# A change to a kernel

A Trainium2 kernel in raw Bass. Each change is traced through the code before it is run; then its result is given, and at the end why.

## The inputs

The reference program's inputs, by name, type and shape:

~~~text
x: float32 [3125, 32]
src: int32 [100000]
dst: int32 [100000]
edge_attr_3: float32 [100000, 3]
L0_gnn_w: float32 [4, 32, 32]
L0_gnn_fc_w: float32 [1, 64]
L0_gnn_fc_b: float32 [1]
L0_gnn_bias: float32 [32]
L1_gnn_Wq: float32 [32, 32]
L1_gnn_Wk: float32 [32, 32]
L1_gnn_Wv: float32 [32, 32]
L1_gnn_Wo: float32 [32, 32]
L2_gnn_W1: float32 [64, 32, 32]
L2_gnn_R1: float32 [32, 32]
L2_gnn_b1: float32 [32]
L2_gnn_g1: float32 [32]
L2_gnn_be1: float32 [32]
L2_gnn_W2: float32 [64, 32, 32]
L2_gnn_R2: float32 [32, 32]
L2_gnn_b2: float32 [32]
L2_gnn_g2: float32 [32]
L2_gnn_be2: float32 [32]
L2_gnn_W3: float32 [64, 32, 32]
L2_gnn_R3: float32 [32, 32]
L2_gnn_b3: float32 [32]
L2_gnn_g3: float32 [32]
L2_gnn_be3: float32 [32]
L3_gnn_Wq: float32 [4, 32, 32]
L3_gnn_Wk: float32 [4, 32, 32]
L3_gnn_Wv: float32 [4, 32, 32]
L3_gnn_Wout: float32 [32, 32]
~~~

## The kernel

This version passes the check below. Parts that the changes do not touch are left out, as marked.

~~~python
import concourse.bass as bass
from concourse import mybir
from contextlib import ExitStack
FP = mybir.dt.float32
BF = mybir.dt.bfloat16
I32 = mybir.dt.int32
U8 = mybir.dt.uint8
ALU = mybir.AluOpType
ACT = mybir.ActivationFunctionType
AX = mybir.AxisListType
P = 128
NODES = 3125
EDGES = 100000
F = 32
H = 4
NT = (NODES + P - 1) // P
# ... lines 17 to 21 left out
R = 8
MAXBLOCKS = (EDGES + R * NODES) // R
G = (MAXBLOCKS + P - 1) // P
NB = G * P
# ... lines 26 to 30 left out
class Chain:
    def __init__(self, eng, sem):
        self.eng, self.sem, self.n = eng, sem, 0
    def __call__(self, ins):
        ins.then_inc(self.sem, 1)
        self.n += 1
        self.eng.wait_ge(self.sem, self.n)
    def add(self, ins):
        ins.then_inc(self.sem, 1)
        self.n += 1
    def sync(self):
        self.eng.wait_ge(self.sem, self.n)
def build(nc, A, out, D, upto=99):
    ctx = ExitStack()
    with ctx:
        def sb(name, shape, dt=FP):
            return ctx.enter_context(nc.sbuf_tensor(name, shape, dt))
        def sem(name):
            return ctx.enter_context(nc.semaphore(name))
        bank = [ctx.enter_context(nc.psum_tensor(f"bank{i}", [P, 512], FP)) for i in range(8)]
        ident = sb("ident", [P, P])
        identb = sb("identb", [P, P], BF)
        iota_i = sb("iota_i", [P, P], I32)
        iota_b = sb("iota_b", [P, P], BF)
        below = sb("below", [P, P])
        above = sb("above", [P, P])
# ... lines 57 to 60 left out
        def carve(n, dt=FP, parts=P):
            k = n if dt in (FP, I32) else (n + 1) // 2
# ... lines 63 to 65 left out
        key_i = [carve(ET, I32, EP) for _ in range(2)]
# ... lines 67 to 70 left out
        tmp_i = carve(ET, I32, EP)
# ... lines 72 to 74 left out
        def carve2(n, dt=FP, parts=P):
            k = n if dt in (FP, I32) else (n + 1) // 2
# ... lines 77 to 90 left out
        pos_st = [sb(f"pos_st{u}", [EP, 2, EB], I32) for u in range(2)]
# ... lines 92 to 95 left out
        nblk_i = sb("nblk_i", [P, NT], I32)
        start = [sb(f"start{k}", [P, NT]) for k in range(2)]
        start_i = [sb(f"start_i{k}", [P, NT], I32) for k in range(2)]
        last_i = [sb(f"last_i{k}", [P, NT], I32) for k in range(2)]
        tot = sb("tot", [P, NT])
        zero = sb("zero", [P, 512])
# ... lines 102 to 104 left out
        s_load = sem("s_load"); s_const = sem("s_const"); s_pool = sem("s_pool")
        s_dve = sem("s_dve"); s_gate = sem("s_gate")
        s_fill = sem("s_fill"); s_filled = sem("s_filled"); s_keys = sem("s_keys")
        s_oh = sem("s_oh"); s_hist = sem("s_hist"); s_histall = sem("s_histall")
        s_nblk = sem("s_nblk"); s_prefix = sem("s_prefix"); s_start = sem("s_start")
        s_base0 = sem("s_base0"); s_flag = sem("s_flag")
        s_oh2 = sem("s_oh2"); s_T = sem("s_T"); s_ohT = sem("s_ohT"); s_key = sem("s_key")
        s_cp = [sem(f"s_cp{k}") for k in range(2)]; s_acc = [sem(f"s_acc{k}") for k in range(2)]
        s_look = sem("s_look"); s_rank = sem("s_rank"); s_pick = sem("s_pick"); s_bl = sem("s_bl"); s_pay = sem("s_pay")
        s_pos = sem("s_pos"); s_sc = [sem(f"s_sc{u}") for u in range(2)]
# ... lines 115 to 123 left out
        comb = sb("comb", [P, G * 32])
        fill0 = comb[:, 0:1024]
        lnm = sb("lnm", [P, NT])
# ... lines 127 to 145 stand in the diff
        w3 = sb("w3", [F, 3, H * F]); w3T = sb("w3T", [F, 3, H * F]); wout = sb("wout", [F, F])
        wqk = sb("wqk", [F, H * F]); wvo = sb("wvo", [F, H * F]); wvocat = sb("wvocat", [P, F])
        cw = sb("cw", [P, 16, F]); cr = sb("cr", [F, 3, F]); cb = sb("cb", [F, 9])
        sel = sb("sel", [H, 2, P]); sel_i = sb("sel_i", [H, 2, P], I32)
        mask = sb("mask", [P, P // R, 16]); mask_i = comb[:, 1024:1024 + 2 * P].bitcast(I32).rearrange("p (b k) -> p b k", b=P // R)
        prt_i = sb("prt_i", [P, 1], I32); prt_f = sb("prt_f", [P, 1])
# ... lines 152 to 167 left out
        m12 = [fill_all[:, u * 2048:(u + 1) * 2048].rearrange("p (j c) -> p j c", j=R) for u in range(2)]
# ... lines 169 to 174 left out
        bn = sb("bn", [F, 8])
        NW = 26
        s_slread = sem("s_slread"); s_yn = sem("s_yn")
# ... lines 178 to 184 stand in the diff
        s_tp = sem("s_tp"); s_tc = sem("s_tc"); s_tabr = sem("s_tabr"); s_tabw = sem("s_tabw")
        s_stage = sem("s_stage"); s_rows = [[sem(f"s_rows{l}_{u}") for u in range(2)] for l in range(6)]
        s_prod = sem("s_prod"); s_raw = sem("s_raw"); s_scored = sem("s_scored"); s_bmax = sem("s_bmax"); s_dif = sem("s_dif")
        s_exp = sem("s_exp"); s_ev = sem("s_ev"); s_den = sem("s_den"); s_wv = sem("s_wv"); s_part = sem("s_part")
        s_partT = sem("s_partT"); s_penr = sem("s_penr"); s_carry = sem("s_carry"); s_runmax = sem("s_runmax")
        s_dd = sem("s_dd"); s_ww = sem("s_ww"); s_w0 = sem("s_w0"); s_wx = sem("s_wx"); s_wE = sem("s_wE")
        s_den1 = sem("s_den1"); s_denS = sem("s_denS"); s_num1 = sem("s_num1"); s_numS = sem("s_numS")
        s_back = sem("s_back"); s_outst = sem("s_outst"); s_outw = [sem(f"s_outw{u}") for u in range(2)]
        s_comb = sem("s_comb"); s_norm = sem("s_norm"); s_aT = sem("s_aT"); s_aTc = sem("s_aTc"); s_fin = sem("s_fin")
        s_xb = sem("s_xb"); s_b12 = sem("s_b12"); s_m12 = sem("s_m12"); s_tb = sem("s_tb"); s_tsb = sem("s_tsb")
        s_msg = sem("s_msg"); s_agg = sem("s_agg"); s_y = sem("s_y"); s_yc = sem("s_yc"); s_bnv = sem("s_bnv"); s_bns = sem("s_bns")
        s_xT = sem("s_xT"); s_xTp = sem("s_xTp"); s_cw = sem("s_cw"); s_cwuse = sem("s_cwuse"); s_xout = sem("s_xout"); s_done = sem("s_done")
        CH = [(c, min(4, NT - c)) for c in range(0, NT, 4)]
        NCH = len(CH)
        ATT = {0: 0, 1: 1, 5: 2}
        CONV = {2: 0, 3: 1, 4: 2}
        TABF = {0: 36, 1: 64, 2: F, 3: F, 4: F, 5: F}
# ... lines 202 to 207 stand in the diff
            body(0, 0, 0)
            with eng.Fori(0, (G - 1) // 2) as i:
                body(2 * i + 1, 1, i)
                body(2 * i + 2, 0, i + 1)
        def batches(eng, body):
            body(0, 0)
            body(1, 1)
            with eng.Fori(1, SORTS // 2) as i:
# ... lines 216 to 219 left out
        def _(sp):
            n = 0
            for k, name in enumerate(("src", "dst")):
                sp.dma_start(key_i[k], A[name].rearrange("(p t) -> p t", p=EP)).then_inc(s_load, 16)
            with nc.allow_non_contiguous_dma(reason="single columns of a few small vectors"):
                W = []
                W.append(sp.dma_start(x[:, 0:NT - 1, :], A["x"][0:(NT - 1) * P, :].rearrange("(t p) f -> p t f", p=P)))
                W.append(sp.dma_start(w0[:, :, :], A["L0_gnn_w"].rearrange("h f o -> f h o")))
                W.append(sp.dma_start(w0cat[:, :], A["L0_gnn_w"].rearrange("h f o -> (h f) o")))
                W.append(sp.dma_start(fcw[:, :, :], A["L0_gnn_fc_w"].rearrange("a (s o) -> a s o", s=2).to_broadcast([F, 2, F])))
                W.append(sp.dma_start(fcb[:, :], A["L0_gnn_fc_b"].rearrange("(a b) -> a b", b=1).to_broadcast([P, 1])))
                W.append(sp.dma_start(bias0[:, :], A["L0_gnn_bias"].rearrange("(a b) -> a b", a=1).to_broadcast([P, F])))
                for i, name in enumerate(("Wk", "Wv", "Wq")):
                    W.append(sp.dma_start(wkvq[:, i * F:(i + 1) * F], A["L1_gnn_" + name]))
                W.append(sp.dma_start(wo[:, :], A["L1_gnn_Wo"]))
                for i, name in enumerate(("Wq", "Wk", "Wv")):
                    W.append(sp.dma_start(w3[:, i, :].rearrange("f (h o) -> f h o", h=H), A["L3_gnn_" + name].rearrange("h f o -> f h o")))
                W.append(sp.dma_start(wout[:, :], A["L3_gnn_Wout"]))
                for i in range(3):
                    W.append(sp.dma_start(cr[:, i, :], A[f"L2_gnn_R{i + 1}"]))
                    for j, name in enumerate(("b", "g", "be")):
                        W.append(sp.dma_start(cb[:, 3 * i + j:3 * i + j + 1], A[f"L2_gnn_{name}{i + 1}"].rearrange("(c a) -> c a", a=1)))
# ... lines 242 to 245 left out
                sp.dma_start(x[0:LASTN, NT - 1, :], A["x"][(NT - 1) * P:NODES, :]).then_inc(s_xl, 16)
            sp.dma_start(attr, A["edge_attr_3"].rearrange("(p t) c -> p (t c)", p=EP)).then_inc(s_load, 16)
            sp.wait_ge(s_fill, 4)
            sp.dma_start(D["slots0"].rearrange("(g c) a -> g (c a)", g=G), comb[0:G, 0:1024]).then_inc(s_filled, 16)
            sp.dma_start(D["slots1"].rearrange("(g c) a -> g (c a)", g=G), fill[0:G, :, :].rearrange("p c a -> p (c a)")).then_inc(s_filled, 16)
            for k in range(2):
                sp.dma_start(D[f"flags{k}"].rearrange("(g c) a -> g (c a)", g=G), zero[0:G, 0:P]).then_inc(s_filled, 16)
# ... lines 253 to 255 left out
            def load_groups(k):
                sp.dma_start(flg[:, :], D[f"flags{k}"].rearrange("(g p) a -> g (p a)", p=P)).then_inc(s_slots, 16)
                w = 4 if k else 1
                sp.dma_start(comb[:, 0:G * R * w].rearrange("p (g c) -> p g c", g=G),
# ... lines 260 to 269 stand in the diff
                rowsrc = (tab[:, 0:NT * f].rearrange("p (t c) -> p t c", c=f) if l in (0, 1) else h[:, :, :])
                sp.dma_start(D[f"tab{l}"][0:NT * P, :].rearrange("(t p) c -> p t c", p=P), rowsrc).then_inc(s_tabw, 16)
# ... lines 272 to 278 stand in the diff
                src = out_st if l in ATT else cout
                def store(g, u, o):
# ... lines 281 to 287 stand in the diff
            for l in range(LAYERS):
                if l < 2:
                    if l:
                        sp.wait_ge(s_done, 1)
                    load_groups(l)
                if l in CONV:
# ... lines 294 to 299 stand in the diff
            sp.dma_start(out[0:(NT - 1) * P, :].rearrange("(t p) f -> p t f", p=P), x[:, 0:NT - 1, :]).then_inc(s_xout, 16)
            sp.dma_start(out[(NT - 1) * P:NODES, :], x[0:LASTN, NT - 1, :]).then_inc(s_xout, 16)
            sp.wait_ge(s_xout, 32)
        @block.gpsimd
        def _(pool):
            c = Chain(pool, s_pool)
            c.add(nc.gpsimd.memset(ident[:, :], 0.0))
            c.add(nc.gpsimd.memset(below[:, :], 1.0))
            c.add(nc.gpsimd.memset(above[:, :], 1.0))
            c.add(nc.gpsimd.memset(ones[:, :], 1.0))
            c(nc.gpsimd.iota(iota_i[:, :], pattern=[[1, P]], base=0, channel_multiplier=0))
            nc.gpsimd.affine_select(out=ident[:, :], in_=ident[:, :], compare_op=ALU.not_equal, fill=1.0, base=0,
# ... lines 312 to 314 left out
            nc.gpsimd.affine_select(out=above[:, :], in_=above[:, :], compare_op=ALU.is_gt, fill=0.0, base=0,
# ... lines 316 to 320 left out
            nc.gpsimd.iota(prt_i[:, :], pattern=[[0, 1]], base=0, channel_multiplier=1).then_inc(s_const, 1)
# ... lines 322 to 331 left out
            for k in range(2):
                for t in range(NT):
                    n = P if t < NT - 1 else LASTN
                    pool.indirect_dma_start(
                        out=D[f"flags{k}"], out_offset=bass.IndirectOffsetOnAxis(ap=start_i[k][0:n, t:t + 1], axis=0),
                        in_=ones[0:n, 0:1], in_offset=None).then_inc(s_flag, 16)
            def scatter(g, u):
                gates[0] = g
                gate((s_pos, g + 1))
                for j in range(EB):
                    pool.indirect_dma_start(
                        out=D["slots1"], out_offset=bass.IndirectOffsetOnAxis(ap=pos_st[u][:, 1, j:j + 1], axis=0),
                        in_=pay_st[u][:, j, :], in_offset=None).then_inc(s_sc[u], 16)
                    pool.indirect_dma_start(
# ... lines 346 to 369 stand in the diff
                if l == 1:
                    pool.wait_ge(s_slread, 1)
                w = PF[l] + H if l in ATT else F
                for t in range(NT):
                    pool.indirect_dma_start(
                        out=comb[:, t * w:(t + 1) * w], out_offset=None, in_=D[f"blk{l}"],
                        in_offset=bass.IndirectOffsetOnAxis(ap=last_i[0 if l == 0 else 1][:, t:t + 1], axis=0)).then_inc(s_comb, 16)
        @block.vector
        def _(dve):
# ... lines 379 to 383 left out
            v.memset(zero[:, :], 0.0).then_inc(s_fill, 1)
            dve.wait_ge(s_const, 8)
            c.add(v.tensor_copy(identb[:, :], ident[:, :]))
            c.add(v.tensor_copy(iota_b[:, :], iota_i[:, :]))
            c(v.memset(onesb[:, :], 1.0))
            v.memset(x[:, NT - 1, :], 0.0).then_inc(s_xpad, 1)
            c.add(v.memset(eps[:, :], EPS))
# ... lines 391 to 396 stand in the diff
            dve.wait_ge(s_w, 16 * NW)
            for i in range(2):
                c(v.tensor_tensor(wtmp[:, :, :], w0[:, :, :], fcw[:, i:i + 1, :].to_broadcast([F, H, F]), ALU.mult))
# ... lines 400 to 411 left out
            def onehots(g, u, done):
                for k in range(2):
                    v.tensor_tensor(ohlo[k][u], iota_b[0:EP, None, :].to_broadcast([EP, EB, P]),
                                    lo_b[k][:, bass.ds(g * EB, EB)].unsqueeze(2).to_broadcast([EP, EB, P]),
                                    ALU.is_equal).then_inc(done, 1)
                    v.tensor_tensor(ohhi[k][u], iota_b[0:EP, None, 0:NT].to_broadcast([EP, EB, NT]),
                                    hi_b[k][:, bass.ds(g * EB, EB)].unsqueeze(2).to_broadcast([EP, EB, NT]),
                                    ALU.is_equal).then_inc(done, 1)
            def count(g, u):
                if not (isinstance(g, int) and g < 2):
# ... lines 422 to 425 left out
            for k in range(2):
# ... lines 427 to 435 left out
                c(v.tensor_tensor(start[k][:, :], start[k][:, :], tot[:, :], ALU.subtract))
# ... lines 437 to 443 left out
            def columns(g, u):
                onehots(g, u, s_oh2)
                for k in range(2):
                    v.tensor_copy(lo_st[u][:, k, :], lo_b[k][:, bass.ds(g * EB, EB)]).then_inc(s_oh2, 1)
                    v.tensor_scalar(hi_st[u][:, k, :], hi_b[k][:, bass.ds(g * EB, EB)], 128.0, None, ALU.mult).then_inc(s_oh2, 1)
                    v.tensor_copy(keys_st[u][:, k, :], key_f[k][:, bass.ds(g * EB, EB)]).then_inc(s_oh2, 1)
            def positions(g, u):
                dve.wait_ge(s_key, g + 1)
                for k in range(2):
                    for j in range(EB):
                        v.scalar_tensor_tensor(junk[:, k * EB + j, :], keyrow[k][j], keys_st[u][:, k, j:j + 1],
                                               below[0:EP, 0:EP], ALU.is_equal, ALU.mult,
# ... lines 456 to 463 left out
                if not (isinstance(g, int) and g < 2):
                    dve.wait_ge(s_sc[u], (g - u) * (EB * 16))
                v.tensor_copy(pay_st[u][:, :, :], payload[:, bass.ds(g * EB, EB), :]).then_inc(s_pay, 1)
                v.tensor_copy(srt_st[u][:, :], key_f[1][:, bass.ds(g * EB, EB)]).then_inc(s_pay, 1)
# ... lines 468 to 475 left out
            with dve.Fori(1, SORTS // 2) as i:
# ... lines 477 to 487 left out
            c(v.reciprocal(rcnt[:, :], rcnt[:, :]))
            dve.wait_ge(s_xl, 16)
# ... lines 490 to 501 stand in the diff
                c(v.tensor_scalar(valid[:, :, :], slot, float(DUMMY), None, ALU.is_lt))
                c(v.tensor_scalar(pen[:, :, :], valid[:, :, :], -1.0, BIG, ALU.add, ALU.mult))
                if k:
                    for n, (j, fld) in enumerate((j, fld) for j in range(R) for fld in range(4)):
                        dve.wait_ge(s_slT, n + 1)
                        dst = idx_c[:, 0:G, j] if fld == 0 else attr_c[:, fld - 1, :, j]
                        v.tensor_copy(dst, bank[4 + n % 2][:, 0:G]).then_inc(s_slc, 1)
                    dve.wait_ge(s_slc, 32)
# ... lines 510 to 515 left out
                        for kk in range(4):
                            c(v.tensor_scalar(line, a, -1.0, 1.0 + kk, ALU.mult, ALU.add))
                            c(v.scalar_tensor_tensor(hats[:, :, d, kk], a, 1.0 - kk, line, ALU.add, ALU.min))
# ... lines 519 to 525 stand in the diff
                c(v.tensor_reduce(lnm[:, :], x[:, :, :], AX.X, ALU.add))
                c(v.tensor_scalar(lnm[:, :], lnm[:, :], 1.0 / F, None, ALU.mult))
                c(v.tensor_tensor(cx, x[:, :, :], lnm[:, :].unsqueeze(2).to_broadcast([P, NT, F]), ALU.subtract))
# ... lines 529 to 533 left out
                c(v.tensor_tensor(cx, cx, lns[:, :].unsqueeze(2).to_broadcast([P, NT, F]), ALU.mult))
# ... lines 535 to 540 left out
            def node_tables(l):
                a, f, q, w = ATT[l], TABF[l], QF[l], WAYS[l]
# ... lines 543 to 557 left out
                        v.tensor_copy(qt[:, t:t + m, F:], ps[:, :, F:]).then_inc(s_tc, 1)
                dve.wait_ge(s_tc, 2 * NCH * (a + 1))
                c.sync()
# ... lines 561 to 571 stand in the diff
                    dve.wait_ge(s_stage, l * (G + 2))
                for u in range(2):
                    stage(l, u, u)
# ... lines 575 to 582 stand in the diff
                        v.scalar_tensor_tensor(sc_[:, :, :], dif[:, :, :], 0.2, dif[:, :, :], ALU.mult, ALU.max).then_inc(s_raw, 1)
                    elif l == 1:
                        pr = prod[:, 0:R * F].rearrange("p (r c) -> p r c", c=F)
                        v.tensor_tensor(pr, X[:, :, 0:F], Q.unsqueeze(1).to_broadcast([P, R, F]), ALU.mult).then_inc(s_prod, 1)
                        dve.wait_ge(s_prod, n)
                        v.tensor_reduce(sc_[:, :, :].rearrange("p r h -> p (r h)"), prod[:, 0:R * F].rearrange("p (a c) -> p a c", c=F // H), AX.X, ALU.add).then_inc(s_raw, 1)
                    else:
                        pr = prod[:, :].rearrange("p (r h c) -> p r h c", h=H, c=F)
                        v.tensor_tensor(pr, X.unsqueeze(2).to_broadcast([P, R, H, F]),
                                        Q.rearrange("p (h c) -> p h c", h=H).unsqueeze(1).to_broadcast([P, R, H, F]), ALU.mult).then_inc(s_prod, 1)
# ... lines 593 to 595 left out
                    v.tensor_tensor(sc_[:, :, :], sc_[:, :, :], pen[:, bass.ds(g, 1), :].rearrange("p a r -> p (a r)").unsqueeze(2).to_broadcast([P, R, H]), ALU.add).then_inc(s_scored, 1)
                    dve.wait_ge(s_scored, n)
                    if not (isinstance(g, int) and g == 0 and a == 0):
# ... lines 599 to 601 left out
                    v.tensor_tensor(dif[:, :, :], sc_[:, :, :], stat[:, H:2 * H].unsqueeze(1).to_broadcast([P, R, H]), ALU.subtract).then_inc(s_dif, 1)
                def weigh(g, u):
                    n = a * G + g + 1
                    dve.wait_ge(s_exp, n)
                    v.tensor_tensor(ex[:, :, :], ex[:, :, :], valid[:, bass.ds(g, 1), :].rearrange("p a r -> p (a r)").unsqueeze(2).to_broadcast([P, R, H]), ALU.mult).then_inc(s_ev, 1)
                    dve.wait_ge(s_ev, n)
                    v.tensor_reduce(stat[:, 0:H], ex[:, :, :].rearrange("p r h -> p h r"), AX.X, ALU.add).then_inc(s_den, 1)
                def sums(g, u):
                    n = a * G + g + 1
                    X = rows[u][:, 0:R * f].rearrange("p (r c) -> p r c", c=f)
                    if l == 1:
                        pr = prod[:, 0:R * F].rearrange("p (r h c) -> p r h c", h=H, c=F // H)
                        v.tensor_tensor(pr, X[:, :, F:2 * F].rearrange("p r (h c) -> p r h c", h=H),
                                        ex[:, :, :].unsqueeze(3).to_broadcast([P, R, H, F // H]), ALU.mult).then_inc(s_wv, 1)
                        dve.wait_ge(s_wv, n)
                        v.tensor_reduce(part[:, 0:F], prod[:, 0:R * F].rearrange("p (r c) -> p c r", c=F), AX.X, ALU.add).then_inc(s_part, 1)
                    else:
                        pr = prod[:, :].rearrange("p (r h c) -> p r h c", h=H, c=F)
                        v.tensor_tensor(pr, X[:, :, 0:F].unsqueeze(2).to_broadcast([P, R, H, F]),
                                        ex[:, :, :].unsqueeze(3).to_broadcast([P, R, H, F]), ALU.mult).then_inc(s_wv, 1)
# ... lines 622 to 625 left out
                def carry_max(g):
                    n = a * G + g + 1
                    sm = same[0:H, bass.ds(g * P, P)]
# ... lines 629 to 635 left out
                    v.tensor_tensor(dd[:, 0, :], bank[1][0:H, P:2 * P], runmax[:, 1:P + 1], ALU.subtract).then_inc(s_dd, 1)
                    v.tensor_tensor(dd[:, 1, :], runmax[:, 0:P], runmax[:, 1:P + 1], ALU.subtract).then_inc(s_dd, 1)
                    dve.wait_ge(s_dd, 3 * n - 1)
                    v.tensor_scalar(dd[:, 1, :], dd[:, 1, :], 0.0, None, ALU.min).then_inc(s_dd, 1)
                def carry_den(g, u):
                    n = a * G + g + 1
                    sm = same[0:H, bass.ds(g * P, P)]
# ... lines 643 to 656 left out
                def body(g, u, o):
                    scores(g, u, o)
                    carry_max(g - 1)
                    weigh(g, u)
                    carry_den(g - 1, 1 - u)
                    sums(g, u)
                    carry_num(g - 1, 1 - u)
# ... lines 664 to 672 left out
            def attention_nodes(l):
# ... lines 674 to 680 left out
                for hh in range(H):
                    m = pf // H
                    v.tensor_tensor(cm[:, :, hh * m:(hh + 1) * m], cm[:, :, hh * m:(hh + 1) * m],
                                    cm[:, :, pf + hh:pf + hh + 1].to_broadcast([P, NT, m]), ALU.mult).then_inc(s_norm, 1)
# ... lines 685 to 689 left out
                if l == 0:
                    v.tensor_tensor(x[:, :, :], x[:, :, :], bias0[:, None, :].to_broadcast([P, NT, F]), ALU.add).then_inc(s_done, 1)
# ... lines 692 to 694 left out
            def convolution(l):
                q = CONV[l]
                dve.wait_ge(s_stage, l * (G + 2))
# ... lines 698 to 700 left out
                def body(g, u, o):
                    n = q * G + g + 1
                    X = rows[u][:, 0:R * F].rearrange("p (j c) -> p j c", c=F)
                    hat = hats[:, bass.ds(g * R, R), :, :]
                    if not (isinstance(g, int) and g < 2 and q == 0):
                        dve.wait_ge(s_tb, n - 2)
                    v.tensor_tensor(b12[:, :, :].rearrange("p j (b a) -> p j b a", b=4),
                                    hat[:, :, 2, :].unsqueeze(3).to_broadcast([P, R, 4, 4]),
                                    hat[:, :, 1, :].unsqueeze(2).to_broadcast([P, R, 4, 4]), ALU.mult).then_inc(s_b12, 1)
                    dve.wait_ge(s_b12, n)
                    v.tensor_tensor(m12[u].rearrange("p j (b k) -> p j b k", k=16), b12[:, :, :].unsqueeze(2).to_broadcast([P, R, P // R, 16]),
                                    mask[:, :, :].unsqueeze(1).to_broadcast([P, R, P // R, 16]), ALU.mult).then_inc(s_m12, 1)
                    dve.wait_ge(s_rows[l][u], (o + 1) * (R * 16))
                    v.tensor_tensor(xb[u], X.unsqueeze(2).to_broadcast([P, R, 4, F]),
                                    hat[:, :, 0, :].unsqueeze(3).to_broadcast([P, R, 4, F]), ALU.mult).then_inc(s_xb, 1)
                    dve.wait_ge(s_xb, n)
                    stage(l, g + 2, u)
                    if not (isinstance(g, int) and g < 2):
                        scan(g - 2, u)
                def scan(g, u):
                    n = q * G + g + 1
                    dve.wait_ge(s_msg, n)
# ... lines 723 to 736 left out
            def conv_nodes(l):
# ... lines 738 to 741 left out
                v.tensor_tensor(cm, cm, rcnt[:, :].unsqueeze(2).to_broadcast([P, NT, F]), ALU.mult).then_inc(s_yn, 1)
# ... lines 743 to 752 left out
                v.tensor_scalar(var, var, 1.0 / NODES, None, ALU.mult).then_inc(s_bnv, 1)
# ... lines 754 to 765 left out
            for l in range(LAYERS):
# ... lines 767 to 772 left out
                if l in ATT:
# ... lines 774 to 780 left out
        def _(pe):
            mm = nc.tensor.matmul
            pe.wait_ge(s_fill, 4)
            for k in range(2):
                mm(hist[k], zero[:, 0:P], zero[:, 0:NT], start=True, stop=False)
            def count(g, u):
                pe.wait_ge(s_oh, 4 * g + 4)
                for k in range(2):
                    for j in range(EB):
                        last = mm(hist[k], ohlo[k][u][:, j, :], ohhi[k][u][:, j, :], start=False, stop=False)
                last.then_inc(s_hist, 1)
            batches(pe, count)
            for k in range(2):
                mm(hist[k], zero[:, 0:P], zero[:, 0:NT], start=False, stop=True).then_inc(s_histall, 1)
            for k in range(2):
# ... lines 796 to 798 left out
                mm(bank[3][:, 0:NT], above[:, :], nblk[k][:, :], start=True, stop=True)
                mm(bank[3][:, NT:2 * NT], ones[:, :], nblk[k][:, :], start=True, stop=True).then_inc(s_prefix, 1)
            pe.wait_ge(s_start, 2)
            for k in range(2):
                mm(hist[k], ident[:, :], start[k][:, :], start=True, stop=True).then_inc(s_acc[k], 1)
            def rank(g, u):
                first = isinstance(g, int) and g == 0
                pe.wait_ge(s_oh2, 10 * g + 10)
                for k in range(2):
                    if k or not first:
# ... lines 809 to 812 left out
                for j in range(EB):
                    for k in range(2):
                        pe.wait_ge(s_cp[k], EB * g + j + 1)
                        mm(hist[k], ohlo[k][u][:, j, :], ohhi[k][u][:, j, :], start=False, stop=True,
                           skip_group_check=True).then_inc(s_acc[k], 1)
                if not first:
                    pe.wait_ge(s_pick, 2 * g)
                for k in range(2):
                    pe.wait_ge(s_ohT, 2 * g + k + 1)
                    for j in range(EB):
                        last = mm(look[k][:, j, :], ohloT[k][:, j, :], base_sb[k][:, j, :], start=True, stop=True)
                    last.then_inc(s_look, 1)
                if not first:
                    pe.wait_ge(s_rank, 16 * g)
                for k in range(2):
                    for j in range(EB):
                        lo = lo_st[u][:, k, j:j + 1].to_broadcast([EP, EP])
                        hi = hi_st[u][:, k, j:j + 1].to_broadcast([EP, EP])
                        mm(keyrow[k][j], lo, identb[0:EP, 0:EP], start=True, stop=False)
                        last = mm(keyrow[k][j], hi, identb[0:EP, 0:EP], start=False, stop=True)
                last.then_inc(s_key, 1)
            batches(pe, rank)
            tr = nc.tensor.transpose
            def bank_ours(i):
                mm(bank[i][0:F, 0:1], zero[:, 0:F], zero[:, 0:1], start=True, stop=True)
            pe.wait_ge(s_wT, 3)
            pe.wait_ge(s_rank, 16 * SORTS)
            for hh in range(H):
                one = slice(hh * F, (hh + 1) * F)
                mm(bank[3][0:F, hh * F:(hh + 1) * F], w3T[:, 0, one], w3T[:, 1, one], start=True, stop=True)
                last = mm(bank[3][0:F, P + hh * F:P + (hh + 1) * F], w3T[:, 2, one], wout[:, :], start=True, stop=True)
            last.then_inc(s_wp, 1)
            def prepare(k):
# ... lines 846 to 854 stand in the diff
                        if n >= 2:
                            pe.wait_ge(s_slc, n - 1)
                        view = fill_all[0:G, j * 512:(j + 1) * 512].rearrange("g (s c) -> g s c", c=4)
                        tr(bank[4 + n % 2][:, 0:G], view[:, :, fld], ident[0:G, 0:G]).then_inc(s_slT, 1)
            def h_transposed(n):
                pe.wait_ge(s_h, n + 1)
                for i, (t, m) in enumerate(CH):
                    if i >= 2:
                        pe.wait_ge(s_hTc, NCH * n + i - 1)
                    for k in range(m):
                        last = tr(bank[4 + i % 2][0:F, k * P:(k + 1) * P], h[:, t + k, :], ident[:, :])
                    last.then_inc(s_hTp, 1)
            def node_tables(l):
                a, w = ATT[l], WAYS[l]
                wt = {0: wa, 1: wkvq, 5: wqk}[l]
                pe.wait_ge(s_hTc, NCH * ((0, 1, 2, 5).index(l) + 1))
                for i, (t, m) in enumerate(CH):
                    if i >= 2:
                        pe.wait_ge(s_tc, 2 * NCH * a + 2 * (i - 1))
                    for k in range(m):
                        last = mm(bank[6 + i % 2][:, k * w:(k + 1) * w], hT[:, (t + k) * P:(t + k + 1) * P], wt[:, :], start=True, stop=True)
# ... lines 876 to 881 stand in the diff
                    pe.wait_ge(s_part, n)
                    tr(bank[0][0:pf, 0:P], part[:, 0:pf], ident[:, :])
                    tr(bank[1][0:H, 0:P], stat[:, 0:H], ident[:, :])
                    tr(bank[1][0:H, P:2 * P], stat[:, H:2 * H], ident[:, :]).then_inc(s_partT, 1)
                def outward(g, u):
                    n = a * G + g + 1
                    pe.wait_ge(s_w0, n)
                    mm(bank[2][:, 0:2 * P], sel[:, 0 if pf == P else 1, :], ww[:, :, :].rearrange("p a b -> p (a b)"),
# ... lines 890 to 892 left out
                    if not (isinstance(g, int) and g == 0):
                        pe.wait_ge(s_outst, l * G + g)
                    if pf < P:
# ... lines 896 to 910 stand in the diff
                w = pf + H
                wt = {0: w0cat, 1: wo, 5: wvocat}[l]
                cm = comb[:, 0:NT * w].rearrange("p (t c) -> p t c", c=w)
                pe.wait_ge(s_norm, 4 * (a + 1))
                pe.wait_ge(s_vod, 64)
                def products(i):
                    t, m = CH[i]
                    pe.wait_ge(s_aTc, NCH * a + i + 1)
                    for k in range(m):
                        n = t + k
                        last = mm(bank[6 + n // 16][:, (n % 16) * F:(n % 16 + 1) * F], aT[i % 2][0:pf, k * P:(k + 1) * P], wt[:, :], start=True, stop=True)
                    return last
                for i, (t, m) in enumerate(CH):
                    for k in range(m):
                        last = tr(bank[4 + i % 2][0:pf, k * P:(k + 1) * P], cm[:, t + k, 0:pf], ident[:, :])
# ... lines 926 to 929 left out
            def convolution(l):
                q = CONV[l]
                pe.wait_ge(s_cw, 16 * (q + 1))
                def outer(g, u):
# ... lines 934 to 936 left out
                    if not (isinstance(g, int) and g == 0):
                        pe.wait_ge(s_tsb, n - 1)
                    for j in range(R):
                        last = mm(bank[4 + j // 2][:, (j % 2) * 2 * P:(j % 2 + 1) * 2 * P], xb[u][:, j, :, :].rearrange("p k c -> p (k c)"),
                                  m12[u][:, j, :], start=True, stop=True)
                    last.then_inc(s_tb, 1)
                def weights(g, u):
                    n = q * G + g + 1
                    pe.wait_ge(s_tsb, n)
                    if not (isinstance(g, int) and g == 0):
                        pe.wait_ge(s_agg, n - 1)
                    for k in range(16):
                        last = mm(bank[2][0:F, 0:P], cw[:, k, :], tsb[u][:, k, :], start=(k == 0), stop=(k == 15))
                    last.then_inc(s_msg, 1)
                def back(g, u):
                    n = q * G + g + 1
                    pe.wait_ge(s_agg, n)
                    if not (isinstance(g, int) and g == 0):
                        pe.wait_ge(s_outst, l * G + g)
                    bank_ours(3)
                    tr(bank[3][:, 0:F], aggS[u][:, :], ident[0:F, 0:F]).then_inc(s_back, 1)
                def body(g, u, o):
                    outer(g, u)
                    if not (isinstance(g, int) and g == 0):
                        weights(g - 1, 1 - u)
                        if not (isinstance(g, int) and g == 1):
                            back(g - 2, u)
# ... lines 964 to 966 left out
                with pe.Fori(1, (G - 1) // 2) as i:
# ... lines 968 to 972 left out
            def conv_nodes(l):
# ... lines 974 to 976 left out
                for i, (t, m) in enumerate(CH):
                    if i >= 2:
                        pe.wait_ge(s_yc, NCH * q + i - 1)
                    last = mm(bank[4 + i % 2][0:F, 0:m * P], cr[:, q, :], hT[:, t * P:(t + m) * P], start=True, stop=False)
                    for k in range(m):
                        last = mm(bank[4 + i % 2][0:F, k * P:(k + 1) * P], cm[:, t + k, :], ident[:, :], start=False, stop=(k == m - 1))
                    last.then_inc(s_y, 1)
                pe.wait_ge(s_xT, q + 1)
                for i, (t, m) in enumerate(((0, 16), (16, NT - 16))):
                    for k in range(m):
                        last = tr(bank[6 + i][:, k * F:(k + 1) * F], hT[:, (t + k) * P:(t + k + 1) * P], ident[0:F, 0:F])
# ... lines 988 to 1003 left out
        def _(act):
            def rank(g, u):
                first = isinstance(g, int) and g == 0
# ... lines 1007 to 1021 left out
            def attention(l):
# ... lines 1023 to 1035 left out
                def outs(g, u, o):
                    act.wait_ge(s_back, l * G + g + 1)
                    if not (isinstance(g, int) and g < 2):
                        act.wait_ge(s_outw[u], 16 * (per(u) * l + o))
                    elif l:
                        act.wait_ge(s_outw[u], 16 * per(u) * l)
                    cp(out_st[u][:, 0:pf + H], bank[3][:, 0:pf + H], ACT.Copy).then_inc(s_outst, 1)
                def body(g, u, o):
                    exps(g)
                    carries(g - 1)
                    outs(g - 2, u, o - 1)
                    spread(g - 1)
# ... lines 1048 to 1053 left out
                with act.Fori(2, (G - 1) // 2) as i:
# ... lines 1055 to 1061 left out
            def attention_nodes(l):
                a, pf = ATT[l], PF[l]
# ... lines 1064 to 1066 left out
            def convolution(l):
                q = CONV[l]
                def body(g, u, o):
                    n = q * G + g + 1
                    act.wait_ge(s_tb, n)
                    if not (isinstance(g, int) and g < 2):
                        act.wait_ge(s_msg, n - 2)
                    view = tsb[u].rearrange("p k n -> p n k")
                    for b in range(4):
                        last = cp(view[:, 32 * b:32 * b + 32, :], bank[4 + b][:, :].rearrange("p (n k) -> p n k", k=16), ACT.Copy)
                    last.then_inc(s_tsb, 1)
                    if not (isinstance(g, int) and g < 2):
                        outs(g - 2, u, o - 1)
                def outs(g, u, o):
                    act.wait_ge(s_back, l * G + g + 1)
                    if isinstance(g, int) and g < 2:
                        act.wait_ge(s_outw[u], 16 * per(u) * l)
                    else:
                        act.wait_ge(s_outw[u], 16 * (per(u) * l + o))
# ... lines 1086 to 1090 left out
                with act.Fori(2, (G - 1) // 2) as i:
# ... lines 1092 to 1104 left out
            for l in range(LAYERS):
                if l in (0, 1, 2, 5):
                    layernorm((0, 1, 2, 5).index(l))
                if l in ATT:
# ... lines 1109 to 1113 left out
LAYERS = 6
_NAMES = ["x", "src", "dst", "edge_attr_3"]
_SCRATCH = {
# ... lines 1117 to 1123 stand in the diff
    import numpy as np
    import concourse.bacc as bacc
    from concourse.bass_utils import run_bass_kernel_spmd as run
    nc = bacc.Bacc("TRN2", target_bir_lowering=False, num_devices=1)
    arrays, A = {}, {}
    for n, v in inputs.items():
        a = np.ascontiguousarray(v)
        arrays["in_" + n] = a
        A[n] = nc.dram_tensor("in_" + n, a.shape, mybir.dt.from_np(a.dtype), kind="ExternalInput").ap()
# ... lines 1133 to 1138 stand in the diff
~~~

## The check

Each version is built for the chip and then run in the instruction-level simulator with its race detector on. The run must end, and the outputs must be finite and agree with the reference within bounds. A version can fail by a data race, a semaphore race, a deadlock, NaN or inf, wrong values, a read of memory that it has not written, or a refusal by the build. The simulator fills memory that was never written with NaN and refuses most reads of bytes that still belong to an earlier tile.

## Change 1, to the kernel above

~~~diff
--- before.py
+++ after.py
@@ -127,19 +127,24 @@
         lns = sb("lns", [P, NT])
         rcnt = sb("rcnt", [P, NT])
         eps = sb("eps", [P, 1])
-        idx_a = sb("idx_a", [P, G + 2, R + 1], I32)
+        idx_a = sb("idx_a", [P, G + 2, R], I32)
         idx_c = sb("idx_c", [P, G + 2, R], I32)
         valid = sb("valid", [P, G, R])
         pen = sb("pen", [P, G, R])
         same = sb("same", [F, NB], U8)
-        idx_st = [sb(f"idx_st{u}", [P, R + 1], I32) for u in range(2)]
+        idx_st = [sb(f"idx_st{u}", [P, R], I32) for u in range(2)]
         rows = [sb(f"rows{u}", [P, R * 64]) for u in range(2)]
-        qrow = [sb(f"qrow{u}", [P, P]) for u in range(2)]
+        window = [sb(f"window{u}", [P, P]) for u in range(2)]
+        spread_q = [sb(f"spread_q{u}", [P, P]) for u in range(2)]
+        loc_g = sb("loc_g", [G, P], U8)
+        first_i = sb("first_i", [G, 1], I32)
+        part_f = sb("part_f", [P, 1])
         flg = sb("flg", [G, P])
         cum = sb("cum", [G, P])
-        nodeid = sb("nodeid", [G, P])
+        starts_g = sb("starts_g", [G, 1])
         same_g = sb("same_g", [G, P], U8)
         fill_all = fill[:, :, :].rearrange("p c a -> p (c a)")
+        loc = fill_all.bitcast(U8)[:, 0:(G + 2) * P]
         w0 = sb("w0", [F, H, F]); w0cat = sb("w0cat", [P, F]); fcw = sb("fcw", [F, 2, F]); fcb = sb("fcb", [P, 1])
         bias0 = sb("bias0", [P, F]); wa = sb("wa", [F, 2 * H]); wtmp = sb("wtmp", [F, H, F])
         wkvq = sb("wkvq", [F, 3 * F]); wo = sb("wo", [F, F])
@@ -178,7 +183,7 @@
         done_of = {0: 1, 1: 2, 4: 3, 5: 4}
         s_xpad = sem("s_xpad"); s_xl = sem("s_xl")
         s_w = sem("s_w"); s_sel = sem("s_sel"); s_prep = sem("s_prep"); s_off = sem("s_off"); s_nid = sem("s_nid")
-        s_nidT = sem("s_nidT"); s_same = sem("s_same"); s_samew = sem("s_samew"); s_samer = sem("s_samer"); s_slots = sem("s_slots")
+        s_first = sem("s_first"); s_win = [sem(f"s_win{u}") for u in range(2)]; s_E = sem("s_E"); s_q = sem("s_q"); s_same = sem("s_same"); s_samew = sem("s_samew"); s_samer = sem("s_samer"); s_slots = sem("s_slots")
         s_wT = sem("s_wT"); s_wp = sem("s_wp"); s_vo = sem("s_vo"); s_vod = sem("s_vod")
         s_slT = sem("s_slT"); s_slc = sem("s_slc")
         s_var = sem("s_var"); s_std = sem("s_std"); s_h = sem("s_h"); s_hTp = sem("s_hTp"); s_hTc = sem("s_hTc")
@@ -202,6 +207,7 @@
         QF = {0: H, 1: F, 5: H * F}
         PF = {0: P, 1: F, 5: P}
         WAYS = {0: 2 * H, 1: 3 * F, 5: H * F}
+        tabw = {l: sum(64 if m in ATT else 32 for m in range(l + 1)) for l in range(LAYERS)}
         def per(u):
             return G // 2 + (1 - u)
         def groups(eng, body):
@@ -260,10 +266,18 @@
                              D[f"slots{k}"].rearrange("(g p r) a -> p g (r a)", p=P, r=R)).then_inc(s_slots, 16)
                 if k:
                     sp.dma_start(fill_all[0:G, :], D["slots1"].rearrange("(g c) a -> g (c a)", g=G)).then_inc(s_slots, 16)
-                sp.wait_ge(s_same, k + 1)
+                sp.wait_ge(s_same, 2 * (k + 1))
                 sp.dma_start(D[f"same{k}"].rearrange("(g p) -> g p", p=P), same_g[:, :]).then_inc(s_samew, 16)
-                sp.wait_ge(s_samew, 16 * (k + 1))
+                sp.dma_start(D[f"loc{k}"].rearrange("(g p) -> g p", p=P), loc_g[:, :]).then_inc(s_samew, 16)
+                sp.wait_ge(s_nid, k + 1)
+                sp.dma_start(D[f"first{k}"].rearrange("(g a) -> g a", a=1), first_i[:, :]).then_inc(s_samew, 16)
+                sp.wait_ge(s_samew, 48 * (k + 1))
                 sp.dma_start(same[:, :], D[f"same{k}"].rearrange("(a n) -> a n", a=1).to_broadcast([F, NB])).then_inc(s_samer, 16)
+                if k:
+                    sp.wait_ge(s_slc, 32)
+                load_loc(k)
+            def load_loc(k):
+                sp.dma_start(loc[:, 0:NB], D[f"loc{k}"].rearrange("(a n) -> a n", a=1).to_broadcast([P, NB])).then_inc(s_samer, 16)
             def tables(l):
                 sp.wait_ge(s_tabr, l + 1)
                 f = TABF[l]
@@ -272,7 +286,8 @@
                 sp.dma_start(D[f"tab{l}"][NT * P:NT * P + 1, :], zero[0:1, 0:f]).then_inc(s_tabw, 16)
                 if l in QF:
                     q = QF[l]
-                    sp.dma_start(D[f"q{l}"].rearrange("(t p) c -> p t c", p=P),
+                    sp.dma_start(D[f"q{l}"][NT * P:, :], zero[:, 0:q]).then_inc(s_tabw, 16)
+                    sp.dma_start(D[f"q{l}"][0:NT * P, :].rearrange("(t p) c -> p t c", p=P),
                                  wide[:, 0:NT * q].rearrange("p (t c) -> p t c", c=q)).then_inc(s_tabw, 16)
             def blocks_out(l):
                 w = PF[l] + H if l in ATT else F
@@ -281,7 +296,27 @@
                     sp.wait_ge(s_outst, l * G + g + 1)
                     sp.dma_start(D[f"blk{l}"].rearrange("(g p) c -> g p c", p=P)[bass.ds(g, 1), :, :].rearrange("a p c -> (a p) c"),
                                  src[u][:, 0:w]).then_inc(s_outw[u], 16)
-                groups(sp, store)
+                def fetch(g, u, o):
+                    k = 0 if l == 0 else 1
+                    n0 = sp.value_load(D[f"first{k}"].rearrange("(a g) -> a g", a=1)[:, bass.ds(g, 1)], min_val=0, max_val=NODES - 1)
+                    if not (isinstance(g, int) and g < 2):
+                        sp.wait_ge(s_q, ATT[l] * G + g - 1)
+                    sp.dma_start(window[u][:, 0:QF[l]], D[f"q{l}"][bass.ds(n0, P), :]).then_inc(s_win[u], 16)
+                if l not in ATT:
+                    groups(sp, store)
+                    return
+                sp.wait_ge(s_tabw, tabw[l])
+                fetch(0, 0, 0)
+                fetch(1, 1, 0)
+                fetch(2, 0, 1)
+                store(0, 0, 0)
+                with sp.Fori(1, (G - 1) // 2) as i:
+                    fetch(2 * i + 1, 1, i)
+                    store(2 * i - 1, 1, i - 1)
+                    fetch(2 * i + 2, 0, i + 1)
+                    store(2 * i, 0, i)
+                store(G - 2, 1, (G - 3) // 2)
+                store(G - 1, 0, (G - 1) // 2)
             sp.wait_ge(s_vo, 1)
             for hh in range(H):
                 sp.dma_start(wvocat[hh * F:(hh + 1) * F, :], wvo[:, hh * F:(hh + 1) * F]).then_inc(s_vod, 16)
@@ -294,6 +329,9 @@
                     if CONV[l]:
                         sp.wait_ge(s_msg, CONV[l] * G)
                     sp.dma_start(cw[:, :, :], A[f"L2_gnn_W{CONV[l] + 1}"].rearrange("(k q) c o -> (q c) k o", q=4)).then_inc(s_cw, 16)
+                if l == 5:
+                    sp.wait_ge(s_msg, 3 * G)
+                    load_loc(1)
                 tables(l)
                 blocks_out(l)
             sp.wait_ge(s_done, LAYERS if LAYERS < 3 else max(2, LAYERS - 2))
@@ -346,24 +384,18 @@
                         out=D["slots0"], out_offset=bass.IndirectOffsetOnAxis(ap=pos_st[u][:, 0, j:j + 1], axis=0),
                         in_=srt_st[u][:, j:j + 1], in_offset=None).then_inc(s_sc[u], 16)
             batches(pool, scatter)
-            tabw = 0
             for l in range(LAYERS):
-                tabw += 48 if l in ATT else 32
                 def gather(g, u, o):
                     gates[0] = SORTS + l * G + g
                     need = [(s_stage, l * (G + 2) + g + 1)]
                     if isinstance(g, int) and g == 0:
-                        need.append((s_tabw, tabw))
+                        need.append((s_tabw, tabw[l]))
                     gate(*need)
                     f = TABF[l]
                     for r in range(R):
                         pool.indirect_dma_start(
                             out=rows[u][:, r * f:(r + 1) * f], out_offset=None, in_=D[f"tab{l}"],
                             in_offset=bass.IndirectOffsetOnAxis(ap=idx_st[u][:, r:r + 1], axis=0)).then_inc(s_rows[l][u], 16)
-                    if l in QF:
-                        pool.indirect_dma_start(
-                            out=qrow[u][:, 0:QF[l]], out_offset=None, in_=D[f"q{l}"],
-                            in_offset=bass.IndirectOffsetOnAxis(ap=idx_st[u][:, R:R + 1], axis=0)).then_inc(s_rows[l][u], 16)
                 groups(pool, gather)
                 pool.wait_ge(s_outw[0], 16 * (G // 2 + 1) * (l + 1))
                 pool.wait_ge(s_outw[1], 16 * (G // 2) * (l + 1))
@@ -391,6 +423,7 @@
             c.add(v.memset(idx_a[:, G:G + 2, :], 0))
             c(v.memset(idx_c[:, G:G + 2, :], 0))
             c.add(v.tensor_single_scalar(sel[:, :, :], sel_i[:, :, :], 0.0, op=ALU.is_equal))
+            c(v.tensor_copy(part_f[:, :], prt_i[:, :]))
             c(v.tensor_single_scalar(prt_i[:, :], prt_i[:, :], R.bit_length() - 1, op=ALU.arith_shift_right))
             c(v.tensor_copy(prt_f[:, :], prt_i[:, :]))
             c(v.tensor_scalar(mask[:, :, :], mask_i, prt_f[:, 0:1], None, ALU.is_equal))
@@ -490,12 +523,11 @@
             def prepare(k):
                 dve.wait_ge(s_slots, 32 if k == 0 else 80)
                 c(v.tensor_tensor_scan(cum[:, :], ones[0:G, :], flg[:, :], 0.0, ALU.mult, ALU.add))
+                v.tensor_copy(starts_g[:, :], cum[:, P - 1:P]).then_inc(s_prep, 1)
                 v.tensor_scalar(same_g[:, :], flg[:, :], -1.0, 1.0, ALU.mult, ALU.add).then_inc(s_same, 1)
-                v.tensor_copy(nodeid[:, 0:1], cum[:, P - 1:P]).then_inc(s_prep, 1)
+                v.tensor_scalar(loc_g[:, :], cum[:, :], cum[:, 0:1], None, ALU.subtract).then_inc(s_same, 1)
                 dve.wait_ge(s_off, k + 1)
-                v.tensor_scalar(nodeid[:, :], cum[:, :], bank[3][0:G, 0:1], -1.0, ALU.add, ALU.add).then_inc(s_nid, 1)
-                dve.wait_ge(s_nidT, k + 1)
-                c.add(v.tensor_copy(idx_a[:, 0:G, R], bank[3][:, 0:G]))
+                v.tensor_scalar(first_i[:, :], cum[:, 0:1], bank[3][0:G, 0:1], -1.0, ALU.add, ALU.add).then_inc(s_nid, 1)
                 w = 4 if k else 1
                 slot = comb[:, 0:G * R * w].rearrange("p (g r c) -> p g r c", r=R, c=w)[:, :, :, 0]
                 c.add(v.tensor_copy(idx_a[:, 0:G, 0:R], slot))
@@ -519,7 +551,7 @@
                     hf = work[:, 0:G * R * 12]
                     v.tensor_scalar(hf, hf, 0.0, None, ALU.max).then_inc(s_slread, 1)
                     dve.wait_ge(s_slread, 1)
-                dve.wait_ge(s_samer, 16 * (k + 1))
+                dve.wait_ge(s_samer, 32 * (k + 1))
             def layernorm(n):
                 cx = comb[:, 0:NT * F].rearrange("p (t f) -> p t f", f=F)
                 sq = wide[:, 0:NT * F].rearrange("p (t f) -> p t f", f=F)
@@ -561,11 +593,16 @@
                 v.memset(runmax[:, P:P + 1], -BIG).then_inc(s_tabr, 1)
             def stage(l, g, u):
                 base = l * (G + 2)
-                src, n = (idx_a, R + 1) if l in ATT else (idx_c, R)
-                v.tensor_copy(idx_st[u][:, 0:n], src[:, bass.ds(g, 1), :].rearrange("p a c -> p (a c)")).then_inc(s_stage, 1)
+                src = idx_a if l in ATT else idx_c
+                if l in ATT:
+                    v.tensor_scalar(spread_q[u][:, :], loc[:, bass.ds(g * P, P)], part_f[:, 0:1], None, ALU.is_equal).then_inc(s_E, 1)
+                v.tensor_copy(idx_st[u][:, :], src[:, bass.ds(g, 1), :].rearrange("p a c -> p (a c)")).then_inc(s_stage, 1)
             def attention(l):
                 a, f, q, pf = ATT[l], TABF[l], QF[l], PF[l]
                 dve.wait_ge(s_tabr, l + 1)
+                if l == 5:
+                    dve.wait_ge(s_samer, 80)
+                c.add(v.memset(loc[:, NB:], 0))
                 c.add(v.memset(numS[1][:, P - 1:P], 0.0))
                 c(v.memset(denS[1][:, P - 1:P], 0.0))
                 if l:
@@ -575,8 +612,9 @@
                 def scores(g, u, o):
                     n = a * G + g + 1
                     X = rows[u][:, 0:R * f].rearrange("p (r c) -> p r c", c=f)
-                    Q = qrow[u][:, 0:q]
-                    dve.wait_ge(s_rows[l][u], (o + 1) * ((R + 1) * 16))
+                    Q = bank[4 + u][:, 0:q]
+                    dve.wait_ge(s_q, n)
+                    dve.wait_ge(s_rows[l][u], (o + 1) * (R * 16))
                     if l == 0:
                         v.tensor_tensor(dif[:, :, :], X[:, :, F:F + H], Q.unsqueeze(1).to_broadcast([P, R, H]), ALU.add).then_inc(s_prod, 1)
                         dve.wait_ge(s_prod, n)
@@ -846,9 +884,7 @@
                 pe.wait_ge(s_prep, k + 1)
                 if k == 0:
                     pe.wait_ge(s_vo, 1)
-                mm(bank[3][0:G, 0:1], above[0:G, 0:G], nodeid[:, 0:1], start=True, stop=True).then_inc(s_off, 1)
-                pe.wait_ge(s_nid, k + 1)
-                tr(bank[3][:, 0:G], nodeid[:, :], ident[0:G, 0:G]).then_inc(s_nidT, 1)
+                mm(bank[3][0:G, 0:1], above[0:G, 0:G], starts_g[:, :], start=True, stop=True).then_inc(s_off, 1)
                 if k:
                     pe.wait_ge(s_slots, 80)
                     for n, (j, fld) in enumerate((j, fld) for j in range(R) for fld in range(4)):
@@ -876,6 +912,10 @@
                     last.then_inc(s_tp, 1)
             def attention(l):
                 a, pf = ATT[l], PF[l]
+                def query(g, u, o):
+                    pe.wait_ge(s_win[u], 16 * (a * per(u) + o + 1))
+                    pe.wait_ge(s_E, a * (G + 2) + g + 1)
+                    mm(bank[4 + u][:, 0:QF[l]], spread_q[u][:, :], window[u][:, 0:QF[l]], start=True, stop=True).then_inc(s_q, 1)
                 def inward(g):
                     n = a * G + g + 1
                     pe.wait_ge(s_den, n)
@@ -896,15 +936,17 @@
                         bank_ours(3)
                     tr(bank[3][:, 0:pf], numS[u][0:pf, :], ident[0:pf, 0:pf])
                     tr(bank[3][:, pf:pf + H], denS[u][:, :], ident[0:H, 0:H]).then_inc(s_back, 1)
-                def body(g, u):
+                def body(g, u, o):
+                    query(g, u, o)
                     outward(g - 1, 1 - u)
                     inward(g)
+                query(0, 0, 0)
                 inward(0)
-                body(1, 1)
-                body(2, 0)
+                body(1, 1, 0)
+                body(2, 0, 1)
                 with pe.Fori(1, (G - 1) // 2) as i:
-                    body(2 * i + 1, 1)
-                    body(2 * i + 2, 0)
+                    body(2 * i + 1, 1, i)
+                    body(2 * i + 2, 0, i + 1)
                 outward(G - 1, 0)
             def attention_nodes(l):
                 a, pf = ATT[l], PF[l]
@@ -1117,7 +1159,7 @@
     "slots0": (NB * R, 1), "slots1": (NB * R, 4), "flags0": (NB, 1), "flags1": (NB, 1),
     "tab0": (DUMMY + 1, 36), "tab1": (DUMMY + 1, 64), "tab2": (DUMMY + 1, F), "tab3": (DUMMY + 1, F),
     "tab4": (DUMMY + 1, F), "tab5": (DUMMY + 1, F),
-    "q0": (NT * P, H), "q1": (NT * P, F), "q5": (NT * P, P),
+    "q0": ((NT + 1) * P, H), "q1": ((NT + 1) * P, F), "q5": ((NT + 1) * P, P),
     "blk0": (NB, P + H), "blk1": (NB, F + H), "blk2": (NB, F), "blk3": (NB, F), "blk4": (NB, F), "blk5": (NB, P + H),
 }
 def kernel(**inputs):
@@ -1133,6 +1175,8 @@
     D = {n: nc.dram_tensor("d_" + n, s, FP, kind="Internal").ap() for n, s in _SCRATCH.items()}
     for k in range(2):
         D[f"same{k}"] = nc.dram_tensor(f"d_same{k}", (NB,), U8, kind="Internal").ap()
+        D[f"loc{k}"] = nc.dram_tensor(f"d_loc{k}", (NB,), U8, kind="Internal").ap()
+        D[f"first{k}"] = nc.dram_tensor(f"d_first{k}", (G,), I32, kind="Internal").ap()
     o = nc.dram_tensor("out", (NODES, F), FP, kind="ExternalOutput").ap()
     build(nc, A, o, D)
     return run(nc, [arrays], core_ids=[0]).results[0]["out"]
~~~

### Trace

**Step 1. The diff, hunk by hunk.**
- Buffers: `idx_a`/`idx_st` lose column R. `qrow` and `nodeid` go. `window`, `spread_q`, `loc_g`, `first_i`, `part_f`, `starts_g` come, with `loc`, a U8 view of `fill_all`.
- Semaphores: `s_nidT` out; `s_first`, `s_win[2]`, `s_E`, `s_q` in.
- `tabw` dict: 64 per attention layer, 32 otherwise.
- SP `load_groups`: `s_same` 2 per k, `s_samew` 48 per k, `load_loc`.
- SP `tables`: zero rows `q[NT*P:]`. SP `blocks_out`: `fetch`. SP at l=5: reload of `loc`.
- Pool: the query gather goes.
- DVE: `part_f`; `prepare`; `s_samer` 32 per k; `stage` builds `spread_q`; `attention` memsets the tail of `loc`; `scores` takes Q from `bank[4 + u]`.
- PE: `prepare` uses `starts_g` and drops a transpose; `query` in banks 4 and 5; `body` gains `o`.
- DRAM: q tables of (NT+1)*P rows, `loc{k}`, `first{k}`.

**Step 2. Sizes.** MAXBLOCKS = 125000/8 = 15625, G = 123, NB = 15744, NT = 25. `loc` has 125*128 = 16000 bytes. One row of `fill_all` receives slots1 at 128*8*4 = 4096 floats, 16384 bytes, so the view fits. Added SBUF per partition is about 1024 for `spread_q` plus small tiles, minus 512 for `nodeid` and about 500 for `idx_a`; growth is small.

**Step 3. Is the query arithmetic right?** Each node's first block has flag 1. `cum[:, 0:1]` plus the exclusive sum in bank 3 minus 1 gives the first block's node, and `cum - cum[0]` is at most 127, which U8 holds. `spread_q[p, b] = (loc[b] == p)` is the stationary operand, so `lhsT.T @ window` gives row b = window[loc[b]]. In trailing groups without flags cum is 0, first is 3124 and loc is 0, as the old `nodeid` had it. The window ends at 3124 + 128 = 3252, below 3328.

**Step 4. Is anything in the window unwritten?** Rows 0..3199 come from `wide` and rows 3200..3327 from `zero`. Pad nodes 3125..3199 are now multiplied by 0, so a NaN there would spread. `v.memset(x[:, NT - 1, :], 0.0)` seeds them; later pad rows come from `comb` gathers over all P rows of `last_i`, whose producer is left out. Nothing printed makes them non-finite.

**Step 5. `s_tabw`.** An attention layer issues table, dummy row, zero rows and q: 4*16 = 64. Sums are 64, 128, 160, 192, 224, 288. Pool and `fetch` each wait for the whole total, so partial DMA increments cannot satisfy either wait.

**Step 6. `prepare` without the transpose.** DVE: `cum` through `c(...)`, then `starts_g` (`s_prep`), two `s_same`, then `wait_ge(s_off, k + 1)`, then `first_i` (`s_nid`). PE no longer waits on `s_nid` after writing bank 3. Can PE overwrite bank 3 under the read for `first_i`? Its next write there is `bank_ours(3)` in `outward`, behind `pe.wait_ge(s_part, n)`, and those DVE instructions follow `first_i`. SP waits `s_same` 2, `s_nid` 1, `s_samew` 48, then issues `same` and `loc`: `s_samer` 32, as DVE waits. For k=1 `loc_g` and `first_i` are rewritten only after DVE's earlier `s_samer` wait, itself behind `s_samew`.

**Step 7. The shared bytes of `fill_all`.** For k=1 slots1 lands there and PE transposes from it; `sp.wait_ge(s_slc, 32)` precedes `load_loc(1)`, and all 32 copies follow the transposes. DVE reaches them without `s_samer`, so no cycle. Layers 2 to 4 put `m12` there. At l=5 SP waits `s_msg` 3*123 = 369; each `weights` follows `outer` through `s_tb` and `s_tsb`, so the last `m12` read is over. DVE waits 80 = 64 + 16 before memsetting bytes 15744..16000, which the DMA does not touch. At l=0 the earlier store from `fill` must be finished; the wait on `s_filled` is not printed, though the scatters into slots1 depend on that fill.

**Step 8. Window trips.** `fetch(0)`, `(1)`, `(2)`: the third waits `s_q` at aG+1, query 0. Loop i=1: fetch 3 waits aG+2 (query 1), store 1, fetch 4, store 2. Middle i=30: fetch 61, store 59, fetch 62, store 60. Last i=60: fetch 121, store 119, fetch 122, store 120; then stores 121 and 122. `s_win[0]` has 62 per layer and `s_win[1]` 61, matching `per(u)`. Only one fetch per `s_win[u]` is in flight, since the next needs the preceding query on that buffer.

**Step 9. Can SP and the pipeline lock?** `store(0)` needs `outs(0)`, which ACT runs after `exps(2)`; that needs scores 2, query 2 and window 2, already fetched. `store(1)` needs exps 3, and fetch 3 precedes it. The pattern holds to the end. Across layers, the final store waits for `s_outst`, later than every query.

**Step 10. `spread_q` and banks 4, 5.** `s_E` rises 125 times per attention layer if `stage` runs for g = 0..124, as `s_stage`'s base l*(G+2) requires; PE waits a*125+g+1. Could PE write `bank[4 + u]` for g while DVE reads g-2? PE passed `inward(g-1)`, hence `s_part` for g-1, after both reads. Could DVE rewrite `spread_q[u]` early? The call of `stage(g+2)` is left out; if it follows scores(g), as the idx_st reuse needs, `dve.wait_ge(s_q, n)` covers it. The two parities use different banks. `h_transposed`'s earlier contents are drained before `node_tables`, which waits on the full `s_hTc`.

**Step 11. Legality.** Each changed `tensor_tensor` has one PSUM input (Q) and X in SBUF; the Trainium skill allows VectorE at most one tensor input from PSUM. The output is at most 128 fp32 columns in one bank. `part_f` is copied before the in-place shift of `prt_i`, under `c(...)`. Open points: `sp.value_load` takes a DRAM view with a loop index, and `first_i[:, :]` is a one-column DMA outside `allow_non_contiguous_dma`. Its DRAM side is contiguous and each last dim has one element; the Trainium skill does not say how the builder judges either.

**Step 12. Weighing.** No printed line gives a race, a cycle or a wrong count. The riskiest new access is the reload of `loc` over `m12`, closed by `sp.wait_ge(s_msg, 3 * G)` with `dve.wait_ge(s_samer, 80)`. Remaining doubt is a build refusal of the register load or the one-column store, then pad rows. The forecast is a pass.

Verdict before the run: it passes the check (chance of passing: 74 in 100).

### Result

The version passed the check.

## Why change 1 passed

A near version deadlocked:

~~~text
DeadlockException: Deadlock detected!
simulate(): machine quiescent with 14 timeline(s) still parked — deadlock:
  Core 0: DVE waits for PE, PE waits for SP, SP waits for ACT, ACT waits for DVE.
  The program has branches, so an instruction said to be still to come may never run.
  Core 0: DVE is stuck at I-7258 (FusedRegOps, just before kernel.py:619): s_q (Sem145) is 2 and must be >= 3. PE I-4879 (Matmult, kernel.py:918) would add 1, but comes 1 instruction after I-4878, where PE is stuck; 12 more instruc
~~~

From that version to this one:

~~~diff
--- before.py
+++ after.py
@@ -309,11 +309,11 @@
                 fetch(0, 0, 0)
                 fetch(1, 1, 0)
+                fetch(2, 0, 1)
                 store(0, 0, 0)
                 with sp.Fori(1, (G - 1) // 2) as i:
-                    fetch(2 * i, 0, i)
+                    fetch(2 * i + 1, 1, i)
                     store(2 * i - 1, 1, i - 1)
-                    fetch(2 * i + 1, 1, i)
+                    fetch(2 * i + 2, 0, i + 1)
                     store(2 * i, 0, i)
-                fetch(G - 1, 0, (G - 1) // 2)
                 store(G - 2, 1, (G - 3) // 2)
                 store(G - 1, 0, (G - 1) // 2)
~~~

The likeliest break is the order of loads and stores on SP. SP issues both `fetch` and `store`, and a `store` blocks it on `s_outst`. ACT raises `s_outst` for group g in `outs(g)`, and its body places that after `exps(g + 2)`. Those exponentials need `scores` of g+2, whose `dve.wait_ge(s_q, n)` needs `query` of g+2, which waits for `window` g+2. So `fetch(g + 2)` must stand before `store(g)`. This version has `fetch(2, 0, 1)` before `store(0, 0, 0)`, and each trip fetches 2i+1 before storing 2i-1 and 2i+2 before storing 2i.

The near version put `store(0, 0, 0)` before `fetch(2 * i, 0, i)` at i = 1. Its message shows the cycle: DVE waits for PE with `s_q` at 2 and needing 3, PE waits for SP, SP for ACT, ACT for DVE. That is query 2 lacking window 2; SP's wait is likely the one in `store(0)`, as the message names no semaphore for it.

The deciding rule comes from the code's program order and the message. The earlier fetch does not overwrite a window in use: `sp.wait_ge(s_q, ATT[l] * G + g - 1)` holds it until query g-2 is done.

On a chip. No chip run of this version is shown, and a pass in the simulator leaves that open.

The trace in hindsight. Step 9 decided it: it names `exps(2)`, scores 2, query 2 and the window already fetched, the chain in the near version's message. Step 6 has one false statement: "Its next write there is `bank_ours(3)`". In layer 0 pf equals P, so `if pf < P:` skips that call; among the printed lines the next write is the transpose of `numS`, still behind the `s_part` wait, and the conclusion stands.

Steps 4, 7 and 10 rested partly on left-out lines: the pad-row producer, the wait on `s_filled`, the place of `stage(g+2)`. Step 9 used ACT's printed body, its first trips being left out. The pass settles, for the checker, that the build accepts `value_load` and the one-column store, and that pad rows brought no NaN.

To carry over. When one queue issues both prefetches and blocking stores, find how many groups ahead the consumer must run before a store's wait can be met, and check that the prefetch for that group stands before the store.
